# A change to a kernel

A Trainium2 kernel in raw Bass. Each change is traced through the code before it is run; then its result is given, and at the end why.

## The inputs

From the reference program:

~~~python
kernel_name = 'mk_adaln_d1_jaxref_r4_2ade34'
~~~

The reference program's inputs, by name, type and shape:

~~~text
L0_attn_x: float32 [2, 2048, 256]
L0_attn_qkv_w: float32 [768, 256]
L0_attn_out_w: float32 [256, 256]
L0_attn_hex_w: float32 [6, 256]
L0_attn_hamming_lambda_logit: float32 []
L0_attn_q6_w: float32 [6, 256]
L0_attn_transforms: float32 [7, 6, 6]
L0_attn_transform_weights: float32 [16, 7]
L0_attn_scale_logit: float32 []
L0_attn_sips_alpha: float32 [1]
L0_attn_sips_beta: float32 [1]
L0_ffn_rw1: float32 [256, 1024]
L0_ffn_rb1: float32 [1024]
L0_ffn_rw2: float32 [1024, 8]
L0_ffn_rb2: float32 [8]
L0_ffn_w1: float32 [8, 256, 1024]
L0_ffn_b1: float32 [8, 1024]
L0_ffn_w2: float32 [8, 1024, 256]
L0_ffn_b2: float32 [8, 256]
L0_c: float32 [2, 256]
L0_wmod: float32 [256, 1536]
~~~

## The kernel

This version passes the check below. Parts that the changes do not touch are left out, as marked.

~~~python
from contextlib import ExitStack
import concourse.bass as bass
from concourse import mybir
ACT = mybir.ActivationFunctionType
ALU = mybir.AluOpType
F32 = mybir.dt.float32
F32R = mybir.dt.float32r
U32 = mybir.dt.uint32
AX_X = mybir.AxisListType.X
ds = bass.ds
P = 128
B, T, D, H, HD, NT, HEX = 2, 2048, 256, 16, 16, 7, 6
NTOK = B * T
HID, E, TOPK = 1024, 8, 2
KC = D // P
BLK = 512
TPB = BLK // P
NBLK = T // BLK
NTILE = NTOK // P
HG = 4
NG = H // HG
NIT = B * NG
ROWS = 64
HROWS = 2 * HEX
BIAS_ROWS = 4 * HROWS + 2
VW = 32
# ... lines 27 to 31 left out
VOID = E * REGION
PAY = D + 4
DIFF_PROB, SECOND_PROB, FIRST_EXPERT, TOKEN = range(D, PAY)
LW = 32
N_RBLK = B * NBLK
assert TPB == 4
N_BLK = B * NBLK
BLOCKS = [(i // NBLK, i % NBLK) for i in range(N_BLK)]
# ... lines 40 to 55 left out
EARLY = 2
# ... lines 57 to 59 left out
PIECES = [(o, half) for o in PARTS for half in ((None,) if o in ("T0", "T1", "L") else (0, 1))]
LAST_CLOSE = FIRST[(N_BLK - 1) * NG - 1] - 7
CLOSES = {i: min(FIRST[i * NG - 1] - 7, LAST_CLOSE * (i - 1) // (N_BLK - EARLY)) for i in range(EARLY, N_BLK)}
OPENS = {i: CLOSES.get(i - 1, 1) for i in range(EARLY, N_BLK)}
SLOT = {0: [(1, "G", None)]}
taken = 0
for i in range(EARLY, N_BLK):
    for n, (o, half) in enumerate(PIECES):
        even = OPENS[i] + n * (CLOSES[i] - OPENS[i]) // len(PIECES)
        step = taken + (CLOSES[i] - OPENS[i] > len(PIECES)) if half == 1 else max(even, taken + 1)
# ... lines 70 to 95 left out
def build(nc, a, out):
    dram = {}
    def scratch(name, shape, dt=F32):
        dram[name] = nc.dram_tensor(name, shape, dt, kind="Internal").ap()
    scratch("q_split", (B * H * 4 * HD, T))
    scratch("k_split", (B * H * 4 * HD, T))
    scratch("u_split", (B * H * BIAS_ROWS, T))
    scratch("code_split", (B * 2 * 4 * HEX, T))
    scratch("v_rows", (B * T, H * VW))
    scratch("o_t", (NIT * P, T))
    scratch("x_rows", (VOID + P, PAY))
    with ExitStack() as ctx:
        modrow = ctx.enter_context(nc.sbuf_tensor("modrow", [P, B * 6 * D], F32))
        ident = ctx.enter_context(nc.sbuf_tensor("ident", [P, P], F32))
        scal = ctx.enter_context(nc.sbuf_tensor("scal", [P, 16], F32))
        rows_sb = ctx.enter_context(nc.sbuf_tensor("rows_sb", [P, NTILE * PAY], F32))
        x_back = ctx.enter_context(nc.semaphore("x_back"))
        with ExitStack() as c2:
# ... lines 114 to 121 stand in the diff
        tile_row = sb(ctx, "tile_row", [P, NET], U32)
        token_f = sb(ctx, "token_f", [P, NTILE + 1])
        all_ones = sb(ctx, "all_ones", [P, P])
        pad_base = sb(ctx, "pad_base", [P, E])
        tile_first = sb(ctx, "tile_first", [P, NET])
        blank = sb(ctx, "blank", [P, PAY])
        pad_row = sb(ctx, "pad_row", [P, E], U32)
        w2_in = ctx.enter_context(nc.semaphore("w2_in"))
        w2 = sb(ctx, "w2", [P, E * HID // P * D])
        with ExitStack() as c2:
            x1_stored = c2.enter_context(nc.semaphore("x1_stored"))
            rw1 = sb(c2, "rw1", [P, KC * HID])
            rw1_hi = sb(c2, "rw1_hi", [P, KC * HID], F32R)
            rw1_lo = sb(c2, "rw1_lo", [P, KC * HID], F32R)
            rw2 = sb(c2, "rw2", [P, HID // P, LW])
            rb1 = sb(c2, "rb1", [P, HID // P])
            rb2 = sb(c2, "rb2", [P, E])
            before = sb(c2, "before", [P, P])
            expert_iota = sb(c2, "expert_iota", [P, E])
            region_base = sb(c2, "region_base", [P, E])
            router_weights = (rw1_hi, rw1_lo, rw2, rb1, rb2, before, all_ones, expert_iota, region_base)
            stats2 = sb(c2, "stats2", [P, NTILE * 2])
            rstd2 = sb(c2, "rstd2", [P, NTILE])
            stage_output(nc, a, dram, modrow, ident, rows_sb, stats2, rstd2, token_f, blank, out,
                         rw1, router_weights, pad_base, tile_first, x_back, x1_stored)
            stage_router(nc, a, dram, modrow, ident, rows_sb, stats2, rstd2, token_f, blank, w2, w2_in, out,
                         router_weights, pad_base, tile_first, tile_expert, expert_f, tile_row, pad_row, x1_stored)
# ... lines 149 to 155 stand in the diff
        wmod = sb("wmod", [P, KC, 6 * D])
        c_t = sb("c_t", [P, KC, B])
        c_silu = sb("c_silu", [P, KC, B])
        c_wide = sb("c_wide", [P, KC, B, P])
# ... lines 160 to 168 stand in the diff
        tw_sum = sb("tw_sum", [HEX, H])
        lat_term = sb("lat_term", [HEX, H, HEX])
        mod_ps = ctx.enter_context(nc.psum_tensor("mod_ps", [P, B * 6 * D], F32))
        XQ = 4
        c_in, w_in, small_in = sem("c_in"), sem("w_in"), sem("small_in")
        x_in = [sem(f"x_in{q}") for q in range(XQ)]
        silu_done, wide_done, mod_done = sem("silu_done"), sem("wide_done"), sem("mod_done")
# ... lines 176 to 178 left out
        block = ctx.enter_context(nc.Block())
        def load_x(sp, q):
            n = NTILE // XQ
            sp.dma_start(x_sb[:, q * n * D:(q + 1) * n * D].rearrange("p (n d) -> p n d", d=D),
                         a["x"].rearrange("(n p) d -> p n d", p=P)[:, q * n:(q + 1) * n, :]).then_inc(x_in[q], 16)
        @block.sync
        def _(sp):
            sp.dma_start(c_t[:, :, :], a["c_t"].rearrange("(k p) b -> p k b", p=P)).then_inc(c_in, 16)
            sp.dma_start(ident[:, :], a["ident"]).then_inc(small_in, 16)
            sp.dma_start(scal[:, 0:4], a["scalars"].partition_broadcast(P)).then_inc(small_in, 16)
            sp.dma_start(trans[:, :, :], a["transforms"]).then_inc(small_in, 16)
            sp.dma_start(tw[:, :, :].rearrange("p h t -> p (h t)"),
                         a["transform_weights"].partition_broadcast(HEX)).then_inc(small_in, 16)
            load_x(sp, 0)
# ... lines 193 to 198 stand in the diff
            act.activation(c_silu[:, :, :], c_t[:, :, :], ACT.Silu).then_inc(silu_done, 1)
            act.wait_ge(small_in, 64)
            act.activation(scal[:, SIG_HAM:SIG_SCALE + 1], scal[:, HAM:SCALE + 1], ACT.Exp,
                           scale=-1.0).then_inc(exp_ready, 1)
            act.wait_ge(exp_in_ready, 1)
# ... lines 204 to 209 stand in the diff
            pe.wait_ge(wide_done, 1)
            for b in range(B):
                for n in range(3):
                    col = b * 6 * D + n * BLK
                    for k in range(KC):
                        mm = pe.matmul(mod_ps[:, col:col + BLK], c_wide[:, k, b, :],
                                       wmod[:, k, n * BLK:(n + 1) * BLK], start=(k == 0), stop=(k == KC - 1))
            mm.then_inc(mod_done, 1)
        @block.vector
        def _(dve):
            done = [0]
            def then_wait(ins):
                done[0] += 1
                ins.then_inc(chain, 1)
                dve.wait_ge(chain, done[0])
# ... lines 225 to 234 left out
            then_wait(dve.tensor_scalar(scal[:, SIG_HAM:SIG_SCALE + 1], scal[:, SIG_HAM:SIG_SCALE + 1],
                                        1.0, None, ALU.add))
            then_wait(dve.reciprocal(scal[:, SIG_HAM:SIG_SCALE + 1], scal[:, SIG_HAM:SIG_SCALE + 1]))
# ... lines 238 to 241 left out
            then_wait(dve.scalar_tensor_tensor(scal[:, ROOM:ROOM + 1], scal[:, ALPHA:ALPHA + 1], -1.0,
                                               scal[:, ALPHA:ALPHA + 1], ALU.mult, ALU.min))
            then_wait(dve.tensor_scalar(scal[:, ROOM:ROOM + 1], scal[:, ROOM:ROOM + 1], SAFE, None, ALU.add))
            then_wait(dve.tensor_reduce(tw_sum[:, :], tw[:, :, :], AX_X, ALU.add))
            then_wait(dve.reciprocal(tw_sum[:, :], tw_sum[:, :]))
            then_wait(dve.tensor_scalar(tw_sum[:, :], tw_sum[:, :], scal[0:HEX, LAT_SCALE:LAT_SCALE + 1], None,
# ... lines 248 to 252 left out
            for t in range(NT):
                dst = lat3 if t == 0 else lat_term[:, :, :]
                then_wait(dve.tensor_tensor(dst, trans[:, t:t + 1, :].broadcast_to([HEX, H, HEX]),
                                            tw[:, :, t:t + 1].broadcast_to([HEX, H, HEX]), ALU.mult))
                if t:
                    then_wait(dve.tensor_tensor(lat3, lat3, lat_term[:, :, :], ALU.add))
            for n in range(NTILE):
                if n % (NTILE // XQ) == 0:
                    dve.wait_ge(x_in[n // (NTILE // XQ)], 16)
# ... lines 262 to 266 left out
            dve.tensor_scalar(rstd[:, :], stats[:, :].rearrange("p (n s) -> p n s", s=2)[:, :, 1], EPS, None,
                              ALU.add).then_inc(var_ready, 1)
            dve.wait_ge(std_ready, 1)
            then_wait(dve.reciprocal(rstd[:, :], rstd[:, :]))
            dve.scalar_tensor_tensor(shift[:, :], stats[:, :].rearrange("p (n s) -> p n s", s=2)[:, :, 0], -1.0,
                                     rstd[:, :], ALU.mult, ALU.mult)
            dve.wait_ge(mod_done, 1)
# ... lines 274 to 293 stand in the diff
        sem = lambda n: ctx.enter_context(nc.semaphore(n))
        k_st = sb("k_st", [P, 2, HG // 2, T], F32R)
        q_mv = sb("q_mv", [P, 2, HG // 2, BLK], F32R)
        w_st = sb("w_st", [P, B, T], F32R)
        u_mv = sb("u_mv", [P, 2, HG // 2, BLK], F32R)
# ... lines 299 to 316 stand in the diff
        code = sb("code", [HROWS, BLK])
        w_hi = sb("w_hi", [HROWS, BLK], F32R)
        w_lo = sb("w_lo", [HROWS, BLK], F32R)
        soft = sb("soft", [HROWS, BLK])
        s_hi = sb("s_hi", [HROWS, BLK], F32R)
        s_lo = sb("s_lo", [HROWS, BLK], F32R)
        soft_abs = sb("soft_abs", [HROWS, BLK])
        l_f = sb("l_f", [H * HEX, BLK])
        l_hi = sb("l_hi", [H * HEX, BLK], F32R)
        l_lo = sb("l_lo", [H * HEX, BLK], F32R)
        lat_abs = sb("lat_abs", [H * HEX, BLK])
# ... lines 328 to 340 stand in the diff
            sem("w_ready"), sem("s_ready"), sem("code_used"), sem("soft_abs_ready"), sem("lo_ready"),
            sem("lat_ready"), sem("lat_abs_ready"), sem("g_ready"))
        dve_chain, pool_chain = sem("dve_chain"), sem("pool_chain")
        st_qk = [sem(f"st_qk{m}") for m in range(4)]
# ... lines 345 to 354 left out
        block = ctx.enter_context(nc.Block())
# ... lines 356 to 397 left out
        def _(sp):
            def load_rows(i):
                b, c = BLOCKS[i]
                if i >= 2:
                    sp.wait_ge(h_ready, TPB * (i - 1))
                row = b * T + c * BLK
                sp.dma_start(x_blk[:, i % 2, :, :], a["x"][row:row + BLK, :].rearrange("(t p) d -> p t d", p=P)
                             ).then_inc(x_in[i % 2], 16)
# ... lines 406 to 409 left out
            def store(i, o):
# ... lines 411 to 433 left out
                elif o == "V1":
                    sp.wait_ge(emptied, EMPTIED[i, "V1"])
                    row = b * T + c * BLK
# ... lines 437 to 443 left out
            def heads(name, n, i, g, cols):
                row = (BLOCKS[i][0] * H + g * HG) * n
                return dram[name][row:row + HG * n, cols]
            def load_keys(it):
# ... lines 448 to 453 left out
                seen, own = slice(0, (c + 1) * BLK), slice(c * BLK, (c + 1) * BLK)
# ... lines 455 to 471 left out
            def load_values(it):
# ... lines 473 to 477 left out
                sp.dma_start(v_sb[:, it % 2, 0:(c + 1) * TPB, :],
                             dram["v_rows"][b * T:b * T + (c + 1) * BLK, g * (HG * VW):(g + 1) * (HG * VW)
                                            ].rearrange("(n p) v -> p n v", p=P)).then_inc(values_in[it % 2], 16)
            def load_codes(i):
                b, c = BLOCKS[i]
                n = 2 * 4 * HEX
# ... lines 484 to 486 left out
                for z in range(2):
                    sp.dma_start(w_st[z * ROWS:z * ROWS + n, b, c * BLK:(c + 1) * BLK].bitcast(F32),
                                 dram["code_split"][b * n:(b + 1) * n, c * BLK:(c + 1) * BLK]).then_inc(codes_in, 16)
            def store_out(it):
                i, g = ITERS[it]
                b, c = BLOCKS[i]
                row = (b * NG + g) * P
# ... lines 494 to 505 stand in the diff
            store(0, "V1")
            sp.wait_ge(pad_ready, 1)
            load_codes(0)
            store(0, "G")
            load_bias(0)
            load_values(0)
            load_rows(2)
# ... lines 513 to 517 left out
            load_rows(3)
            for s in range(NSTEP):
# ... lines 520 to 531 left out
                if s == ROWS_FREE:
# ... lines 533 to 536 left out
                    sp.dma_start(rows_sb[:, :].rearrange("p (n d) -> p n d", d=PAY)[:, :, 0:D],
                                 a["x"].rearrange("(n p) d -> p n d", p=P)).then_inc(x_back, 16)
# ... lines 539 to 546 left out
            def then_wait(ins):
                done[0] += 1
                ins.then_inc(pool_chain, 1)
                pool.wait_ge(pool_chain, done[0])
# ... lines 551 to 623 left out
        def _(pe):
            def project(i, o, half=None):
# ... lines 626 to 629 left out
                if o[0] == "T":
                    k = int(o[1])
                    for t in range(TPB):
                        pe.wait_ge(h_ready, TPB * i + t + 1)
                        mm = pe.transpose(bank[:, t * P:(t + 1) * P], h[:, t, k * P:(k + 1) * P], ident[:, :])
                elif o == "C":
                    pe.wait_ge(emptied, EMPTIED[i, "T1"])
                    for k in halves:
                        mm = pe.matmul(bank[0:HROWS, :], wcode[:, k, :], h_t[:, k, :],
                                       start=(k == 0), stop=(k == KC - 1))
                elif o[0] == "Q":
                    m = int(o[1])
                    for k in halves:
                        mm = pe.matmul(bank, wqkv[:, k, m * P:(m + 1) * P], h_t[:, k, :],
                                       start=(k == 0), stop=(k == KC - 1))
                elif o == "L":
                    pe.wait_ge(code_ready, i + 1)
                    mm = pe.matmul(bank[0:H * HEX, :], lattice[:, :], code[0:HEX, :], start=True, stop=True)
                elif o[0] == "V":
                    for n in halves:
                        t = 2 * int(o[1]) + n
                        for k in range(KC):
                            mm = pe.matmul(bank[:, n * D:(n + 1) * D], h_t[:, k, t * P:(t + 1) * P],
                                           wqkv[:, k, 2 * D:3 * D], start=(k == 0), stop=(k == KC - 1))
                elif o == "G":
                    if 0 in halves:
                        pe.wait_ge(lat_abs_ready, i + 1)
                        mm = pe.matmul(bank[0:H, :], head_sum[:, :], lat_abs[:, :], start=True, stop=False)
                    if 1 in halves:
                        pe.wait_ge(soft_abs_ready, i + 1)
                        mm = pe.matmul(bank[0:H, :], soft_sum[:, :], soft_abs[:, :], start=False, stop=True)
# ... lines 661 to 669 left out
            def raw_scores(s):
# ... lines 671 to 676 left out
                for kt, column, query, width in pieces:
                    for hd in range(HG):
                        row = hd % 2 * ROWS
                        mm = pe.matmul(raw_ps[:, hd, column:column + width],
# ... lines 681 to 683 left out
            def bilinear(s, pair):
# ... lines 685 to 690 left out
                for hd in pair:
                    row = hd % 2 * ROWS
                    if HG * s + hd >= 2:
                        pe.wait_ge(sum_ready, HG * s + hd - 1)
                    for kt, column, query, width in pieces:
                        mm = pe.matmul(bil_ps[:, hd % 2, column:column + width],
# ... lines 697 to 700 left out
            def weighted_values(s):
# ... lines 702 to 711 left out
                for kt, column, query, width in pieces:
                    for hd in range(HG):
                        mm = pe.matmul(o_ps[hd * VW:(hd + 1) * VW, query:query + width],
# ... lines 715 to 788 left out
            def then_wait(ins):
                done[0] += 1
                ins.then_inc(dve_chain, 1)
                dve.wait_ge(dve_chain, done[0])
# ... lines 793 to 863 left out
def skewed(eng, total, lag, unroll, emit):
    peeled = -(-lag // unroll) * unroll
    for m in range(peeled):
        emit(m, m, lambda k: 0 <= m - k < total)
    with eng.Fori(peeled // unroll, total // unroll) as i:
        for u in range(unroll):
            emit(i * unroll + u, u, lambda k: True)
    for m in range(total, total + lag):
        emit(m, m, lambda k: 0 <= m - k < total)
def stage_output(nc, a, dram, modrow, ident, rows_sb, stats2, rstd2, token_f, blank, out, rw1, router_weights,
                 pad_base, tile_first, x_back, x1_stored):
    with ExitStack() as ctx:
        sb = lambda n, s, dt=F32: ctx.enter_context(nc.sbuf_tensor(n, s, dt))
        ps = lambda n, s: ctx.enter_context(nc.psum_tensor(n, s, F32))
        sem = lambda n: ctx.enter_context(nc.semaphore(n))
        OB = 4
        wo = sb("wo", [P, KC, D])
        o_t = sb("o_t_sb", [P, OB, NG, P])
        rden = sb("rden", [P, H])
# ... lines 883 to 888 stand in the diff
        proj_ps = ps("proj_ps", [P, 2, BLK])
        waited = sem("o_waited")
        rw_in, rw2_zeroed, rw1_split = sem("rw_in"), sem("rw2_zeroed"), sem("rw1_split")
        rw1_hi, rw1_lo, rw2, rb1, rb2, before, all_ones, expert_iota, region_base = router_weights
# ... lines 893 to 898 left out
        block = ctx.enter_context(nc.Block())
# ... lines 900 to 944 left out
        def _(pe):
# ... lines 946 to 949 left out
            def step(m, u, active):
# ... lines 951 to 964 left out
                if active(2):
# ... lines 966 to 968 left out
                    for k in range(KC):
                        mm = pe.matmul(proj_ps[:, p, 0:D], attn_t[:, p, k * P:(k + 1) * P], wo[:, k, :],
                                       start=(k == 0), stop=(k == KC - 1))
                    mm.then_inc(proj_mm, 1)
            skewed(pe, NTILE, 2, OB, step)
        @block.scalar
        def _(act):
            act.sem_inc(attn_t_ready, ATT_0)
            with act.Fori(0, NTILE // 2) as i:
                for p in range(2):
# ... lines 979 to 981 left out
                    act.activation(attn_t[:, p, :], a_tr_ps[:, p, 0:D], ACT.Copy).then_inc(attn_t_ready, 1)
# ... lines 983 to 985 left out
        def _(pool):
            pool.sem_inc(x1_ready, X1_0)
            pool.memset(rw2[:, :, :], 0.0).then_inc(rw2_zeroed, 1)
            pool.wait_ge(x_back, 16)
            with pool.Fori(0, NTILE) as n:
                pool.wait_ge(gated_ready, n + (GATED_0 + 1))
                x1 = rows_sb[:, ds(n * PAY, D)]
                pool.tensor_tensor(x1, x1, gated[:, :], ALU.add).then_inc(x1_ready, 1)
            pool.wait_ge(rw_in, 160)
            pool.tensor_copy(rw1_hi[:, :], rw1[:, :]).then_inc(rw1_split, 1)
            pool.wait_ge(rw1_split, 1)
            pool.tensor_tensor(rw1_lo[:, :], rw1[:, :], rw1_hi[:, :].bitcast(F32), ALU.subtract)
        @block.vector
        def _(dve):
# ... lines 1000 to 1005 stand in the diff
            dve.tensor_copy(blank[:, TOKEN:PAY], token_f[:, NTILE:NTILE + 1]).then_inc(blank_ready, 1)
            def step(m, u, active):
                if active(0):
                    heads = o_tr_ps[:, u % 2, :].rearrange("p (h v) -> p h v", v=VW)
# ... lines 1010 to 1014 left out
                    dve.tensor_tensor(attn[:, u % 2, :].rearrange("p (h d) -> p h d", d=HD), heads[:, :, 0:HD],
                                      rden[:, :].rearrange("p (h o) -> p h o", o=1).broadcast_to([P, H, HD]),
                                      ALU.mult).then_inc(attn_ready, 1)
                if active(2):
# ... lines 1019 to 1021 left out
                    gate = modrow[:, ds(n // (NBLK * TPB) * (6 * D) + 2 * D, D)]
                    dve.tensor_tensor(gated[:, :], proj_ps[:, u % 2, 0:D], gate, ALU.mult).then_inc(gated_ready, 1)
                if active(3):
                    n = m - 3
                    dve.wait_ge(x1_ready, n + (X1_0 + 1))
                    dve.bn_stats(bn[:, ds(n * 6, 6)], rows_sb[:, ds(n * PAY, D)]).then_inc(stats_ready, 1)
# ... lines 1028 to 1034 left out
            dve.tensor_scalar(rstd2[:, :], pairs[:, :, 1], EPS, None, ALU.add).then_inc(var_ready, 1)
# ... lines 1036 to 1039 left out
def stage_router(nc, a, dram, modrow, ident, rows_sb, stats2, rstd2, token_f, blank, w2, w2_in, out,
                 router_weights, pad_base, tile_first, tile_expert, expert_f, tile_row, pad_row, x1_stored):
    with ExitStack() as ctx:
        sb = lambda n, s, dt=F32: ctx.enter_context(nc.sbuf_tensor(n, s, dt))
        ps = lambda n, s: ctx.enter_context(nc.psum_tensor(n, s, F32))
        sem = lambda n: ctx.enter_context(nc.semaphore(n))
        HC = HID // P
        SLOTS = TPB * TOPK
        rw1_hi, rw1_lo, rw2, rb1, rb2, before, all_ones, expert_iota, region_base = router_weights
        xn = sb("xn2", [P, 2, D])
        h2_blk = sb("h2_blk", [P, 2, TPB, D])
        h2_hi = sb("h2_hi", [P, 2, KC, BLK], F32R)
        h2_lo = sb("h2_lo", [P, 2, KC, BLK], F32R)
        act_t = sb("act_t", [P, 2, HC, BLK])
        log_sb = sb("log_sb", [P, P])
# ... lines 1055 to 1061 left out
        both = sb("r_both", [P, TPB, E])
        seen = sb("seen", [P, TPB + 1, E])
        row = sb("r_row", [P, TPB, E])
# ... lines 1065 to 1067 left out
        HB = 3
        tr_ps = ps("tr_ps", [P, KC, BLK])
        hid_ps = ps("hid_ps", [P, HB, BLK])
        log_ps = ps("log_ps", [P, BLK])
        lgt_ps = ps("lgt_ps", [P, BLK])
        rank_ps = ps("rank_ps", [P, BLK])
# ... lines 1074 to 1084 left out
        ln_step, h2_ready, tr_mm, h2_t_step, hid_mm, act_ready, log_mm, log_ready, lgt_mm = (
            sem("ln_step"), sem("h2_ready"), sem("tr_mm"), sem("h2_t_step"), sem("hid_mm"), sem("act_ready"),
            sem("log_mm"), sem("log_ready"), sem("lgt_mm"))
        logit_diff_ready, prob_ready = sem("logit_diff_ready"), sem("prob_ready")
        logit_ready, top_ready, index_ready, seen_ready, rank_step, rank_mm, row_step, place_ready = (
            sem("logit_ready"), sem("top_ready"), sem("index_ready"), sem("seen_ready"), sem("rank_step"),
            sem("rank_mm"), sem("row_step"), sem("place_ready"))
        block = ctx.enter_context(nc.Block())
        H2T_0, ACT_0, LOG_0, HIDM_0, LOGM_0, TR_0, H2K_0, H2_0, PL_0 = 2, HC, 1, 2 * HC, 2, 2, 2, 1, 1
        N_RANK = TPB + 4
        N_ROW = 4
        bank_before = lambda hc: hc - HB if hc >= HB else max(
            h for h in range(HC) if h % HB == hc % HB) - HC
        def block_rows(m):
            return rows_sb[:, ds(m * (TPB * PAY), TPB * PAY)].rearrange("p (t d) -> p t d", d=PAY)
        @block.sync
        def _(sp):
            w2v = w2[:, :].rearrange("p (e c n) -> p e c n", e=E, c=HID // P)
            for e in range(E):
                sp.dma_start(w2v[:, e], a["w2"][e].rearrange("(c p) n -> p c n", p=P)).then_inc(w2_in, 16)
            sp.wait_ge(pads_ready, 1)
            for e in range(E):
                row = sp.value_load(pad_row[0:1, e:e + 1], min_val=0, max_val=VOID)
                sp.dma_start(dram["x_rows"][ds(row, P), :], blank[:, :]).then_inc(pads_stored, 16)
            sp.wait_ge(pads_stored, 16 * E)
# ... lines 1110 to 1125 stand in the diff
                    pe.wait_ge(log_ready, n + LOG_0)
                    for hc in range(HC):
                        for t in range(TPB):
                            mm = pe.matmul(log_ps[t * LW:(t + 1) * LW, 0:P], rw2[:, hc, :],
                                           act_t[:, p, hc, t * P:(t + 1) * P],
                                           start=(hc == 0), stop=(hc == HC - 1))
                    mm.then_inc(log_mm, 1)
                if active(1):
                    n, p = m - 1, (u - 1) % 2
                    pe.wait_ge(h2_ready, n * TPB + (TPB + H2_0))
                    pe.wait_ge(h2_t_step, n * 2 + H2T_0)
                    for t in range(TPB):
                        for k in range(KC):
# ... lines 1139 to 1159 stand in the diff
                      ).then_inc(sums_mm, 1)
        @block.scalar
        def _(act):
            act.sem_inc(act_ready, ACT_0)
# ... lines 1164 to 1171 stand in the diff
                    act.wait_ge(log_mm, n + (LOGM_0 - 1))
                    for hc in range(HC):
                        act.wait_ge(hid_mm, n * HC + (hc + 1 + HIDM_0))
                        act.activation(act_t[:, p, hc, :], hid_ps[:, hc % HB, :], ACT.Silu,
                                       bias=rb1[:, hc:hc + 1]).then_inc(act_ready, 1)
# ... lines 1177 to 1183 stand in the diff
                pool.wait_ge(h2_kept, n + 1 + H2K_0)
                pool.wait_ge(place_ready, n + 1 + PL_0)
                for t in range(TPB):
                    for s in range(TOPK):
                        tile = n * TPB + t
                        j = tile * TOPK + s
                        pool.indirect_dma_start(dram["x_rows"],
                                                bass.IndirectOffsetOnAxis(ap=place[:, j:j + 1], axis=0),
                                                rows_sb[:, tile * PAY:(tile + 1) * PAY], None).then_inc(scattered, 16)
            pool.wait_ge(scattered, 16 * NTILE * TOPK)
        @block.vector
        def _(dve):
            def place_rows(n):
                dve.wait_ge(rank_mm, n + 1)
                dve.tensor_tensor(row[:, :, :], rank_ps[:, 0:TPB * E].rearrange("p (t e) -> p t e", e=E),
                                  region_base[:, :].rearrange("p (o e) -> p o e", o=1).broadcast_to([P, TPB, E]),
                                  ALU.add).then_inc(row_step, 1)
                dve.wait_ge(row_step, n * N_ROW + 1)
                for s in range(TOPK):
                    dve.tensor_tensor(picked[:, :, s, :], hot[:, :, s, :], row[:, :, :], ALU.mult
                                      ).then_inc(row_step, 1)
                dve.wait_ge(row_step, n * N_ROW + 3)
                dve.wait_ge(place_ready, n + PL_0)
                dve.sem_inc(waited, 1)
                dve.tensor_reduce(place_f[:, :], picked[:, :, :, :].rearrange("p t s e -> p (t s) e"), AX_X,
                                  ALU.add).then_inc(row_step, 1)
                dve.wait_ge(prob_ready, n + 1)
                dve.wait_ge(h2_kept, n + (H2K_0 + 1))
                dve.sem_inc(waited, 1)
                rows = block_rows(n)
                dve.tensor_copy(rows[:, :, DIFF_PROB], prob_diff[:, :])
                dve.tensor_scalar(rows[:, :, SECOND_PROB], prob_diff[:, :], -0.5, 0.5, ALU.mult, ALU.add)
                dve.tensor_copy(rows[:, :, FIRST_EXPERT], index_f[:, :, 0])
                dve.wait_ge(row_step, n * N_ROW + 4)
                dve.tensor_copy(place[:, ds(n * SLOTS, SLOTS)], place_f[:, :]).then_inc(place_ready, 1)
            def choose(n):
                dve.wait_ge(lgt_mm, n + 1)
                dve.tensor_tensor(logits[:, :, :], lgt_ps[:, 0:P].rearrange("p (t e) -> p t e", e=LW)[:, :, 0:E],
                                  rb2[:, :].rearrange("p (o e) -> p o e", o=1).broadcast_to([P, TPB, E]),
                                  ALU.add).then_inc(logit_ready, 1)
                dve.wait_ge(logit_ready, n + 1)
                dve.sem_inc(waited, 1)
                for t in range(TPB):
                    dve.max(top8[:, t, :], logits[:, t, :]).then_inc(top_ready, 1)
                dve.wait_ge(top_ready, n * TPB + TPB)
                dve.sem_inc(waited, 1)
                for t in range(TPB):
                    dve.max_index(index8[:, t, :], top8[:, t, :], logits[:, t, :]).then_inc(index_ready, 1)
                dve.wait_ge(index_ready, n * TPB + TPB)
                dve.tensor_tensor(logit_diff[:, :], top8[:, :, 0], top8[:, :, 1], ALU.subtract
                                  ).then_inc(logit_diff_ready, 1)
                dve.tensor_copy(index_f[:, :, :], index8[:, :, 0:TOPK]).then_inc(rank_step, 1)
                dve.wait_ge(rank_step, n * N_RANK + 1)
                dve.tensor_tensor(hot[:, :, :, :].rearrange("p t s e -> p (t s) e"),
                                  index_f[:, :, :].rearrange("p t (s o) -> p (t s) o", o=1
                                                             ).broadcast_to([P, SLOTS, E]),
                                  expert_iota[:, :].rearrange("p (o e) -> p o e", o=1).broadcast_to([P, SLOTS, E]),
                                  ALU.is_equal).then_inc(rank_step, 1)
                dve.tensor_copy(seen[:, 0, :], seen[:, TPB, :]).then_inc(rank_step, 1)
                dve.wait_ge(rank_step, n * N_RANK + 3)
                dve.tensor_tensor(both[:, :, :], hot[:, :, 0, :], hot[:, :, 1, :], ALU.add).then_inc(rank_step, 1)
                for t in range(TPB):
                    dve.wait_ge(rank_step, n * N_RANK + (4 + t))
                    dve.tensor_tensor(seen[:, t + 1, :], seen[:, t, :], both[:, t, :], ALU.add
                                      ).then_inc(rank_step, 1)
            def normalise(m, u):
                dve.wait_ge(tr_mm, m + (TR_0 - 1))
                dve.wait_ge(h2_kept, m + (H2K_0 - 1))
                for t in range(TPB):
                    tile = m * TPB + t
                    mod = m // NBLK * (6 * D)
                    dve.tensor_scalar(xn[:, 0, :], rows_sb[:, ds(tile * PAY, D)], rstd2[:, ds(tile, 1)],
                                      stats2[:, ds(tile * 2, 1)], ALU.mult, ALU.add).then_inc(ln_step, 1)
                    dve.wait_ge(ln_step, tile * 2 + 1)
                    dve.wait_ge(h2_ready, tile + H2_0)
                    dve.tensor_tensor(xn[:, 1, :], xn[:, 0, :], modrow[:, ds(mod + 4 * D, D)],
                                      ALU.mult).then_inc(ln_step, 1)
                    dve.wait_ge(ln_step, tile * 2 + 2)
# ... lines 1262 to 1271 stand in the diff
                    dve.tensor_copy(log_sb[:, :], log_ps[:, 0:P]).then_inc(log_ready, 1)
                if active(1):
                    n, p = m - 1, (u - 1) % 2
                    dve.wait_ge(tr_mm, n + (TR_0 + 1))
                    dve.wait_ge(hid_mm, n * HC + (HIDM_0 - HC))
                    dve.tensor_copy(h2_hi[:, p, :, :], tr_ps[:, :, :]).then_inc(h2_t_step, 1)
# ... lines 1278 to 1283 stand in the diff
            dve.sem_inc(h2_t_step, H2T_0)
            dve.sem_inc(log_ready, LOG_0)
            dve.sem_inc(place_ready, PL_0)
# ... lines 1287 to 1293 stand in the diff
                ins.then_inc(chain, 1)
                dve.wait_ge(chain, done[0])
            wide = lambda ap, shape: ap.broadcast_to(shape)
            dve.wait_ge(sums_mm, 1)
            dve.tensor_tensor(pad_row[:, :], rank_ps[:, TPB * E:TPB * E + E], pad_base[:, :], ALU.add
                              ).then_inc(pads_ready, 1)
            then_wait(dve.tensor_scalar(count[:, :], rank_ps[:, TPB * E:TPB * E + E], float(P - 1), None, ALU.add))
# ... lines 1301 to 1312 left out
            then_wait(dve.tensor_scalar(tile_first[:, :], tile_first[:, :], float(P), None, ALU.mult))
# ... lines 1314 to 1316 left out
            then_wait(dve.tensor_reduce(expert_f[:, :], passed[:, :, :], AX_X, ALU.add))
            then_wait(dve.tensor_scalar(expert_f[:, :], expert_f[:, :], float(E - 1), None, ALU.min))
            dve.tensor_copy(tile_expert[:, :], expert_f[:, :])
            then_wait(dve.tensor_scalar(skipped[:, :], padded[:, :], -1.0, float(REGION), ALU.mult, ALU.add))
# ... lines 1321 to 1323 left out
            then_wait(dve.tensor_reduce(row_f[:, :], passed[:, :, :], AX_X, ALU.add))
            then_wait(dve.tensor_tensor(row_f[:, :], row_f[:, :], tile_first[:, :], ALU.add))
            dve.tensor_scalar(tile_row[:, :], row_f[:, :], float(VOID), None, ALU.min)
def stage_experts(nc, a, dram, modrow, ident, tile_expert, expert_f, tile_row, w2, w2_in,
                  out):
    with ExitStack() as ctx:
        sb = lambda n, s, dt=F32: ctx.enter_context(nc.sbuf_tensor(n, s, dt))
        ps = lambda n, s: ctx.enter_context(nc.psum_tensor(n, s, F32))
        sem = lambda n: ctx.enter_context(nc.semaphore(n))
        HC = HID // P
# ... lines 1334 to 1342 left out
        gate = sb("gate2", [P, D])
# ... lines 1344 to 1362 left out
        def _(sp):
            def step(m, u, active):
                if active(0):
# ... lines 1366 to 1368 left out
                    row = sp.value_load(tile_row[0:1, ds(m, 1)], min_val=0, max_val=VOID)
# ... lines 1370 to 1388 left out
        def _(pe):
# ... lines 1390 to 1392 left out
            def step(m, u, active):
# ... lines 1394 to 1400 left out
                if active(1):
# ... lines 1402 to 1405 left out
                    for hc in range(HC):
                        for k in range(KC):
                            mm = pe.matmul(fc1_ps[:, p, hc * P:(hc + 1) * P], w1[:, q, k, hc * P:(hc + 1) * P],
                                           rows_t[:, p, k * P:(k + 1) * P], start=(k == 0), stop=(k == KC - 1))
                    mm.then_inc(fc1_mm, 1)
                if active(2):
# ... lines 1412 to 1417 left out
                    for hc in range(HC):
                        mm = pe.matmul(fc2_ps[:, p, 0:D], hid_t[:, p, hc * P:(hc + 1) * P],
# ... lines 1420 to 1423 left out
        def _(act):
# ... lines 1425 to 1428 left out
            def step(m, u, active):
                if active(1):
# ... lines 1431 to 1434 left out
                    for hc in range(HC):
                        cols = slice(hc * P, (hc + 1) * P)
# ... lines 1437 to 1441 left out
        def _(dve):
# ... lines 1443 to 1446 left out
            gates = [modrow[:, (6 * b + 5) * D:(6 * b + 6) * D] for b in range(B)]
# ... lines 1448 to 1451 left out
            def step(m, u, active):
# ... lines 1453 to 1489 left out
def kernel(**inputs):
# ... lines 1491 to 1494 left out
    flat = np.ascontiguousarray
# ... lines 1496 to 1532 left out
~~~

## The check

Each version is built for the chip and then run in the instruction-level simulator with its race detector on. The run must end, and the outputs must be finite and agree with the reference within bounds. A version can fail by a data race, a semaphore race, a deadlock, NaN or inf, wrong values, a read of memory that it has not written, or a refusal by the build. The simulator fills memory that was never written with NaN and refuses most reads of bytes that still belong to an earlier tile.

## Change 1, to the kernel above

~~~diff
--- before.py
+++ after.py
@@ -114,8 +114,13 @@
             rstd = c2.enter_context(nc.sbuf_tensor("rstd", [P, NTILE], F32))
             shift = c2.enter_context(nc.sbuf_tensor("shift", [P, NTILE], F32))
             lattice = c2.enter_context(nc.sbuf_tensor("lattice", [HEX, H * HEX], F32))
-            stage_modulation(nc, a, modrow, ident, scal, shift, rstd, lattice)
-            stage_front(nc, a, dram, modrow, ident, scal, shift, rstd, lattice, rows_sb, x_back)
+            head_sum = c2.enter_context(nc.sbuf_tensor("head_sum", [H * HEX, H], F32))
+            soft_sum = c2.enter_context(nc.sbuf_tensor("soft_sum", [HROWS, H], F32))
+            p_in = c2.enter_context(nc.semaphore("p_in"))
+            x_in = [c2.enter_context(nc.semaphore(f"xb_in{p}")) for p in range(2)]
+            front = (head_sum, soft_sum, p_in, x_in)
+            stage_modulation(nc, a, modrow, ident, scal, shift, rstd, lattice, rows_sb, front)
+            stage_front(nc, a, dram, modrow, ident, scal, shift, rstd, lattice, rows_sb, x_back, front)
         sb = lambda scope, n, shape, dt=F32: scope.enter_context(nc.sbuf_tensor(n, shape, dt))
         tile_expert = sb(ctx, "tile_expert", [P, NET], U32)
         expert_f = sb(ctx, "expert_f", [P, NET])
@@ -149,7 +154,20 @@
         stage_experts(nc, a, dram, modrow, ident, tile_expert, expert_f, tile_row, w2, w2_in,
                       out)
 HAM, SCALE, ALPHA, BETA, SIG_HAM, SIG_SCALE, HALF_LAM, LAT_SCALE, INV_BETA, ROOM = range(10)
-def stage_modulation(nc, a, modrow, ident, scal, shift, rstd, lattice):
+def borrowed(rows_sb):
+    used = [0]
+    def borrow(n):
+        used[0] += n
+        return rows_sb[:, used[0] - n:used[0]]
+    wqkv = borrow(KC * 3 * D).rearrange("p (k n) -> p k n", k=KC)
+    wcode = borrow(KC * HROWS).rearrange("p (k n) -> p k n", k=KC)
+    x_blk = borrow(2 * TPB * D).rearrange("p (q t d) -> p q t d", q=2, t=TPB)
+    xn = borrow(2 * D).rearrange("p (q d) -> p q d", q=2)
+    h = borrow(TPB * D).rearrange("p (t d) -> p t d", t=TPB)
+    h_t = borrow(KC * BLK).rearrange("p (k t) -> p k t", k=KC)
+    v_st = borrow(TPB * H * VW).rearrange("p (t h v) -> p t h v", t=TPB, h=H)
+    return wqkv, wcode, x_blk, xn, h, h_t, v_st
+def stage_modulation(nc, a, modrow, ident, scal, shift, rstd, lattice, rows_sb, front):
     with ExitStack() as ctx:
         sb = lambda n, s, dt=F32: ctx.enter_context(nc.sbuf_tensor(n, s, dt))
         sem = lambda n: ctx.enter_context(nc.semaphore(n))
@@ -160,9 +178,6 @@
         bn = sb("bn", [P, NTILE, 6])
         x_sb = sb("x_sb", [P, NTILE * D])
         stats = sb("stats", [P, NTILE * 2])
-        gate = sb("gate", [P, D])
-        gate_abs = sb("gate_abs", [P, D])
-        gate_sign = sb("gate_sign", [P, D])
         trans = sb("trans", [HEX, NT, HEX])
         tw = sb("tw", [HEX, H, NT])
         tw_max = sb("tw_max", [HEX, H])
@@ -193,6 +208,17 @@
             sp.dma_start(wmod[:, :, :], a["wmod"].rearrange("(k p) n -> p k n", p=P)).then_inc(w_in, 16)
             for q in range(1, XQ):
                 load_x(sp, q)
+            head_sum, soft_sum, p_in, xb_in = front
+            wqkv, wcode, x_blk = borrowed(rows_sb)[:3]
+            for i in range(EARLY):
+                row = BLOCKS[i][0] * T + BLOCKS[i][1] * BLK
+                sp.dma_start(x_blk[:, i, :, :], a["x"][row:row + BLK, :].rearrange("(t p) d -> p t d", p=P)
+                             ).then_inc(xb_in[i], 16)
+                if i == 0:
+                    sp.dma_start(wcode[:, :, :], a["code_wt"].rearrange("(k p) n -> p k n", p=P)).then_inc(p_in, 16)
+                    sp.dma_start(wqkv[:, :, :], a["qkv_wt"].rearrange("(k p) n -> p k n", p=P)).then_inc(p_in, 16)
+                    sp.dma_start(head_sum[:, :], a["head_sum"]).then_inc(p_in, 16)
+                    sp.dma_start(soft_sum[:, :], a["soft_sum"]).then_inc(p_in, 16)
         @block.scalar
         def _(act):
             act.wait_ge(c_in, 16)
@@ -204,6 +230,11 @@
             act.activation(tw[:, :, :], tw[:, :, :], ACT.Exp, scale=2.0).then_inc(exp_ready, 1)
             act.wait_ge(var_ready, 1)
             act.activation(rstd[:, :], rstd[:, :], ACT.Sqrt).then_inc(std_ready, 1)
+            act.wait_ge(mod_done, 1)
+            for b in range(B):
+                for part in (0, 2, 3, 5):
+                    cols = slice((b * 6 + part) * D, (b * 6 + part + 1) * D)
+                    act.activation(modrow[:, cols], mod_ps[:, cols], ACT.Copy)
         @block.tensor
         def _(pe):
             pe.wait_ge(w_in, 16)
@@ -274,20 +305,9 @@
             for b in range(B):
                 for part in range(6):
                     cols = slice((b * 6 + part) * D, (b * 6 + part + 1) * D)
-                    if part % 3 == 0:
-                        dve.tensor_copy(modrow[:, cols], mod_ps[:, cols])
-                    elif part % 3 == 1:
+                    if part % 3 == 1:
                         dve.tensor_scalar(modrow[:, cols], mod_ps[:, cols], 1.0, None, ALU.add)
-                    else:
-                        then_wait(dve.tensor_copy(gate[:, :], mod_ps[:, cols]))
-                        then_wait(dve.scalar_tensor_tensor(gate_abs[:, :], gate[:, :], -1.0, gate[:, :],
-                                                           ALU.mult, ALU.max))
-                        then_wait(dve.tensor_scalar(gate_abs[:, :], gate_abs[:, :], 0.25, None, ALU.max))
-                        then_wait(dve.tensor_scalar(gate_sign[:, :], mod_ps[:, cols], 0.0, 2.0,
-                                                    ALU.is_ge, ALU.mult))
-                        then_wait(dve.scalar_tensor_tensor(modrow[:, cols], gate_sign[:, :], -1.0,
-                                                           gate_abs[:, :], ALU.add, ALU.mult))
-def stage_front(nc, a, dram, modrow, ident, scal, shift, rstd, lattice, rows_sb, x_back):
+def stage_front(nc, a, dram, modrow, ident, scal, shift, rstd, lattice, rows_sb, x_back, front):
     with ExitStack() as ctx:
         sb = lambda n, s, dt=F32: ctx.enter_context(nc.sbuf_tensor(n, s, dt))
         ps = lambda n, s: ctx.enter_context(nc.psum_tensor(n, s, F32))
@@ -299,18 +319,8 @@
         v_sb = sb("v_sb", [P, 2, T // P, HG * VW])
         probs = sb("probs", [P, NBUF, HG, BLK])
         o_sb = sb("o_sb", [P, 2, BLK])
-        used = [0]
-        def borrow(n):
-            used[0] += n
-            return rows_sb[:, used[0] - n:used[0]]
-        wqkv = borrow(KC * 3 * D).rearrange("p (k n) -> p k n", k=KC)
-        wcode = borrow(KC * HROWS).rearrange("p (k n) -> p k n", k=KC)
-        head_sum = sb("head_sum", [H * HEX, H])
-        soft_sum = sb("soft_sum", [HROWS, H])
-        x_blk = borrow(2 * TPB * D).rearrange("p (q t d) -> p q t d", q=2, t=TPB)
-        xn = borrow(2 * D).rearrange("p (q d) -> p q d", q=2)
-        h = borrow(TPB * D).rearrange("p (t d) -> p t d", t=TPB)
-        h_t = borrow(KC * BLK).rearrange("p (k t) -> p k t", k=KC)
+        head_sum, soft_sum, p_in, x_in = front
+        wqkv, wcode, x_blk, xn, h, h_t, v_st = borrowed(rows_sb)
         qk_f = sb("qk_f", [P, BLK])
         qk_hi = sb("qk_hi", [P, 4, BLK], F32R)
         qk_lo = sb("qk_lo", [P, 4, BLK], F32R)
@@ -328,13 +338,11 @@
         guard = sb("guard", [H, BLK])
         g_hi = sb("g_hi", [H, BLK], F32R)
         g_lo = sb("g_lo", [H, BLK], F32R)
-        v_st = borrow(TPB * H * VW).rearrange("p (t h v) -> p t h v", t=TPB, h=H)
         raw_ps = ps("raw_ps", [P, HG, BLK])
         bil_ps = ps("bil_ps", [P, 2, BLK])
         o_ps = ps("o_ps", [P, BLK])
         part_ps = ps("part_ps", [P, BLK])
-        p_in, pad_ready, ones_ready = sem("p_in"), sem("pad_ready"), sem("ones_ready")
-        x_in = [sem(f"xb_in{p}") for p in range(2)]
+        pad_ready, ones_ready = sem("pad_ready"), sem("ones_ready")
         h_ready, part_mm, emptied, code_ready, hi_ready = (
             sem("h_ready"), sem("part_mm"), sem("emptied"), sem("code_ready"), sem("hi_ready"))
         w_ready, s_ready, code_used, soft_abs_ready, lo_ready, lat_ready, lat_abs_ready, g_ready = (
@@ -494,12 +502,6 @@
                 sp.wait_ge(o_ready, it + 1)
                 sp.dma_start(dram["o_t"][row:row + P, c * BLK:(c + 1) * BLK], o_sb[:, it % 2, :]
                              ).then_inc(o_stored[it % 2], 16)
-            load_rows(0)
-            sp.dma_start(wcode[:, :, :], a["code_wt"].rearrange("(k p) n -> p k n", p=P)).then_inc(p_in, 16)
-            sp.dma_start(wqkv[:, :, :], a["qkv_wt"].rearrange("(k p) n -> p k n", p=P)).then_inc(p_in, 16)
-            sp.dma_start(head_sum[:, :], a["head_sum"]).then_inc(p_in, 16)
-            sp.dma_start(soft_sum[:, :], a["soft_sum"]).then_inc(p_in, 16)
-            load_rows(1)
             for o in ("Q0", "Q1", "C", "L"):
                 store(0, o)
             load_keys(0)
@@ -883,6 +885,9 @@
         attn = sb("attn", [P, 2, D])
         attn_t = sb("attn_t", [P, 2, D])
         gated = sb("gated", [P, D])
+        gate_abs = sb("gate_abs", [P, B * 2, D])
+        gate_sign = sb("gate_sign", [P, B * 2, D])
+        gate_step = sem("gate_step")
         bn = sb("bn2", [P, NTILE * 6])
         o_tr_ps = ps("o_tr_ps", [P, 2, BLK])
         a_tr_ps = ps("a_tr_ps", [P, 2, BLK])
@@ -1000,6 +1005,15 @@
             dve.sem_inc(attn_ready, ATTN_0)
             dve.sem_inc(gated_ready, GATED_0)
             dve.memset(blank[:, :], 0.0).then_inc(blank_ready, 1)
+            gates = modrow[:, :].rearrange("p (g s d) -> p g s d", s=3, d=D)[:, :, 2, :]
+            dve.scalar_tensor_tensor(gate_abs[:, :, :], gates, -1.0, gates, ALU.mult, ALU.max).then_inc(gate_step, 1)
+            dve.tensor_scalar(gate_sign[:, :, :], gates, 0.0, 2.0, ALU.is_ge, ALU.mult)
+            dve.wait_ge(gate_step, 1)
+            dve.tensor_scalar(gate_abs[:, :, :], gate_abs[:, :, :], 0.25, None, ALU.max).then_inc(gate_step, 1)
+            dve.wait_ge(gate_step, 2)
+            dve.scalar_tensor_tensor(gates, gate_sign[:, :, :], -1.0, gate_abs[:, :, :], ALU.add, ALU.mult
+                                     ).then_inc(gate_step, 1)
+            dve.wait_ge(gate_step, 3)
             dve.wait_ge(x_back, 16)
             dve.wait_ge(t_in, 16)
             dve.wait_ge(blank_ready, 1)
@@ -1110,16 +1124,6 @@
         @block.tensor
         def _(pe):
             def step(m, u, active):
-                if active(4):
-                    pe.wait_ge(log_ready, m - 4 + (LOG_0 + 1))
-                    pe.transpose(lgt_ps[:, 0:P], log_sb[:, :], ident[:, :]).then_inc(lgt_mm, 1)
-                if active(5):
-                    n = m - 5
-                    pe.wait_ge(rank_step, n * N_RANK + N_RANK)
-                    flat = lambda t: t.rearrange("p t e -> p (t e)")
-                    pe.matmul(rank_ps[:, 0:TPB * E], before[:, :], flat(both[:, :, :]), start=True, stop=False)
-                    pe.matmul(rank_ps[:, 0:TPB * E], all_ones[:, :], flat(seen[:, 0:TPB, :]),
-                              start=False, stop=True).then_inc(rank_mm, 1)
                 if active(3):
                     n, p = m - 3, (u - 3) % 2
                     pe.wait_ge(act_ready, n * HC + (HC + ACT_0))
@@ -1139,21 +1143,35 @@
                             tr = pe.transpose(tr_ps[:, k, t * P:(t + 1) * P],
                                               h2_blk[:, p, t, k * P:(k + 1) * P], ident[:, :])
                     tr.then_inc(tr_mm, 1)
+                if active(3):
+                    pe.wait_ge(log_ready, m - 3 + (LOG_0 + 1))
+                    pe.transpose(lgt_ps[:, 0:P], log_sb[:, :], ident[:, :]).then_inc(lgt_mm, 1)
                 if active(2):
-                    n, p = m - 2, u % 2
+                    hidden(m - 2, u % 2, range(HC // 2))
+                if active(3):
+                    n = m - 3
+                    pe.wait_ge(rank_step, n * N_RANK + N_RANK)
+                    flat = lambda t: t.rearrange("p t e -> p (t e)")
+                    pe.matmul(rank_ps[:, 0:TPB * E], before[:, :], flat(both[:, :, :]), start=True, stop=False)
+                    pe.matmul(rank_ps[:, 0:TPB * E], all_ones[:, :], flat(seen[:, 0:TPB, :]),
+                              start=False, stop=True).then_inc(rank_mm, 1)
+                if active(2):
+                    hidden(m - 2, u % 2, range(HC // 2, HC))
+            def hidden(n, p, chunks):
+                if chunks[0] == 0:
                     pe.wait_ge(h2_t_step, n * 2 + (H2T_0 + 2))
-                    for hc in range(HC):
-                        pe.wait_ge(act_ready, n * HC + (bank_before(hc) + 1 + ACT_0))
-                        terms = [(w, x, k) for w, x in ((rw1_hi, h2_hi), (rw1_hi, h2_lo), (rw1_lo, h2_hi))
-                                 for k in range(KC)]
-                        for j, (w, x, k) in enumerate(terms):
-                            mm = pe.matmul(hid_ps[:, hc % HB, :], w[:, k * HID + hc * P:k * HID + (hc + 1) * P],
-                                           x[:, p, k, :], start=(j == 0), stop=(j == len(terms) - 1))
-                        mm.then_inc(hid_mm, 1)
+                for hc in chunks:
+                    pe.wait_ge(act_ready, n * HC + (bank_before(hc) + 1 + ACT_0))
+                    terms = [(w, x, k) for w, x in ((rw1_hi, h2_hi), (rw1_hi, h2_lo), (rw1_lo, h2_hi))
+                             for k in range(KC)]
+                    for j, (w, x, k) in enumerate(terms):
+                        mm = pe.matmul(hid_ps[:, hc % HB, :], w[:, k * HID + hc * P:k * HID + (hc + 1) * P],
+                                       x[:, p, k, :], start=(j == 0), stop=(j == len(terms) - 1))
+                    mm.then_inc(hid_mm, 1)
             pe.sem_inc(log_mm, LOGM_0)
             pe.sem_inc(tr_mm, TR_0)
             pe.sem_inc(hid_mm, HIDM_0)
-            skewed(pe, N_RBLK, 5, 2, step)
+            skewed(pe, N_RBLK, 3, 2, step)
             pe.wait_ge(place_ready, N_RBLK + PL_0)
             pe.wait_ge(rank_step, N_RBLK * N_RANK)
             pe.matmul(rank_ps[:, TPB * E:TPB * E + E], all_ones[:, :], seen[:, TPB, :], start=True, stop=True
@@ -1164,8 +1182,8 @@
             act.sem_inc(h2_kept, H2K_0)
             act.wait_ge(x1_stored, 16 * (NTILE // 4))
             def step(m, u, active):
-                if active(5):
-                    act.wait_ge(logit_diff_ready, m - 5 + 1)
+                if active(3):
+                    act.wait_ge(logit_diff_ready, m - 3 + 1)
                     act.activation(prob_diff[:, :], logit_diff[:, :], ACT.Tanh, scale=0.5).then_inc(prob_ready, 1)
                 if active(2):
                     n, p = m - 2, u % 2
@@ -1177,7 +1195,7 @@
                 if active(0):
                     act.wait_ge(h2_ready, m * TPB + (TPB + H2_0))
                     act.activation(block_rows(m)[:, :, 0:D], h2_blk[:, u % 2, :, :], ACT.Copy).then_inc(h2_kept, 1)
-            skewed(act, N_RBLK, 5, 2, step)
+            skewed(act, N_RBLK, 3, 2, step)
         @block.gpsimd
         def _(pool):
             for n in range(N_RBLK):
@@ -1262,10 +1280,6 @@
                     dve.tensor_tensor(h2_blk[:, u % 2, t, :], xn[:, 1, :], modrow[:, ds(mod + 3 * D, D)],
                                       ALU.add).then_inc(h2_ready, 1)
             def step(m, u, active):
-                if active(5):
-                    place_rows(m - 5)
-                if active(4):
-                    choose(m - 4)
                 if active(3):
                     n = m - 3
                     dve.wait_ge(log_mm, n + (LOGM_0 + 1))
@@ -1278,6 +1292,9 @@
                     dve.wait_ge(h2_t_step, n * 2 + (H2T_0 + 1))
                     dve.tensor_tensor(h2_lo[:, p, :, :], tr_ps[:, :, :], h2_hi[:, p, :, :].bitcast(F32),
                                       ALU.subtract).then_inc(h2_t_step, 1)
+                if active(3):
+                    choose(m - 3)
+                    place_rows(m - 3)
                 if active(0):
                     normalise(m, u)
             dve.sem_inc(h2_ready, H2_0)
@@ -1287,7 +1304,7 @@
             dve.memset(seen[:, :, :], 0.0).then_inc(seen_ready, 1)
             dve.tensor_copy(rows_sb[:, :].rearrange("p (n d) -> p n d", d=PAY)[:, :, TOKEN], token_f[:, 0:NTILE])
             dve.wait_ge(seen_ready, 1)
-            skewed(dve, N_RBLK, 5, 2, step)
+            skewed(dve, N_RBLK, 3, 2, step)
             done = [0]
             def then_wait(ins):
                 done[0] += 1
~~~

### Trace

**Step 1. Hunks in order.**
- Kernel body: `head_sum`, `soft_sum`, `p_in` and the two `xb_in` semaphores move out to `c2` and pass as `front`.
- `borrowed(rows_sb)`: the slicing of `rows_sb` becomes a function.
- Modulation: `gate`, `gate_abs`, `gate_sign` go.
- Modulation sync: two `x_blk` loads and four weight loads are added.
- Modulation scalar and vector: ACT copies parts 0, 2, 3, 5 of `mod_ps`; DVE keeps parts 1, 4.
- Front: takes its names from `front` and `borrowed`; six DMAs are removed.
- Output: `gate_abs`, `gate_sign` `[P, 4, 256]`, `gate_step`; the gate clamp runs on DVE.
- Router PE, ACT, DVE: lag 5 becomes 3; `hidden` is split in halves; `choose` and `place_rows` follow the h2 split.

**Step 2. Do the early DMAs land in the right bytes?** Offsets in `borrowed`: wqkv 0..1536, wcode 24 more to 1560, x_blk 2048 to 3608, xn 512 to 4120, h 1024 to 5144, h_t 1024 to 6168, v_st 4·16·32 = 2048 to 8216. `rows_sb` has 32·260 = 8320 columns. The order matches the old borrow calls, so both stages name the same columns. No other printed modulation line touches `rows_sb`, which lives in the outer scope. Both views agree.

**Step 3. Are semaphore counts kept?** `p_in` gets 4·16 = 64 as before, `xb_in[0]` and `xb_in[1]` 16 each. `load_rows(2)` still waits `h_ready, TPB * (i - 1)` = 4 and then adds 16 to `x_in[0]`. Block 0's h tiles come from x_blk slot 0, so the first 16 has been consumed by then. The front's waits on `p_in` and `x_in` are on omitted lines, but the totals they can see are unchanged. The semaphores and `head_sum`, `soft_sum` live in `c2`, past the modulation scope, so nothing is released under a DMA in flight. In modulation the local `x_in` list is not shadowed, because the unpack uses `xb_in`.

**Step 4. Do ACT and DVE collide on `modrow` or `mod_ps`?** ACT writes parts 0, 2, 3, 5 and DVE parts 1, 4, so the SBUF columns are disjoint and all twelve parts are written. Both engines wait `mod_done, 1`, after PE's last matmul. In `mod_ps` a part is 256 fp32, so two parts share a 2 KiB bank: 0 and 1 in bank 0, 4 and 5 in bank 2, and likewise 3 and 5 for b = 1. After Sqrt, ACT goes to part 0; DVE does a reciprocal and `shift`, then part 1. Nothing orders these reads. The Trainium skill's PSUM page says ScalarE and VectorE reads of one bank and quadrant in the same cycle raise `PSUM_COLLISION`, reads against reads included. On the chip this is a true hazard. As a data race it has no write: disjoint columns, read by both. Whether the check counts read against read is not settled by the printed text. This stays open.

**Step 5. Is the gate value intact?** The view `(g s d)` with s=3 at index 2 gives parts 2 and 5 of both batches, matching the old `part % 3 == 2`. The formulas match: max(-g, g), max with 0.25, (g>=0)·2, then (sign-1)·abs. `gate_abs` is waited at `gate_step` 1 and 2. `gate_sign` carries no increment; its reader runs after `wait_ge(gate_step, 2)`, and the later abs maximum on the same in-order engine stands between. The Trainium skill's VectorE page says one intervening DVE op removes the stale read. The in-place write of `gates` comes after both readers. Then `wait_ge(gate_step, 3)` precedes the `gate` use in `step`. The other printed reader is stage_experts' `gates`, a later stage. Values agree with the old ones.

**Step 6. Space.** Output grows by 8 KiB. The visible large items are w2 64 KiB, rows_sb 32.5, rw1 and its splits 24, modrow 12, o_t 8, plus about 22 KiB of gates and small tiles: near 165 KiB of roughly 208. Closed.

**Step 7. Can the router deadlock?** `skewed` with lag 3, unroll 2: peeled 4, loop m = 4..7, tail 8, 9, 10.
Take m = 5. PE: log of block 2 needs all `act_ready` of block 2, made by ACT at m = 4. Transposes of block 4 need normalise(4) and h2_t of block 3, both DVE m = 4. `lgt` of block 2 needs `log_ready` 4, the DVE copy first in m = 5. `hidden(3, first half)` needs `h2_t_step` 10, real 8, DVE m = 4. For hc = 3 it needs act_ready 24+0+1+8 = 33, real 25: ACT's first Silu of block 3, which follows ACT's tanh of block 2.
That tanh needs `logit_diff_ready` 3 from choose(2), which needs only the `lgt` already issued ahead of `hidden`. Rank of block 2 needs `rank_step` 24, also choose(2). place_rows(2) waits `rank_mm` 3 and `prob_ready` 3, both reachable.
DVE's h2 split for block 4 waits hid_mm 32+8 = 40, real 24: blocks 0..2, PE m = 4. No cycle.

**Step 8. First and last trips.** At m = 3, tanh(0) waits 1 from choose(0); PE log(0) waits `act_ready` 16, real 8, from ACT m = 2. At m = 10 only k = 3 is active: log(7), lgt(7), rank(7), choose(7), place_rows(7). The tail wait `place_ready, N_RBLK + PL_0` = 9 is reached. `hidden` is defined before `skewed` calls `step`.

**Step 9. Are buffers reused too early?** `log_sb` for n is written after choose(n-1) waited `lgt_mm`. `lgt_ps` for n is written after `log_ready` n+2, which follows choose(n-1)'s read. `both` and `seen` are rewritten by choose(n+1) after place_rows(n) waited `rank_mm`. `rank_ps` for n+1 waits choose(n+1)'s `rank_step`, after place_rows(n) read it. `logit_diff` and `prob_diff`: place_rows(n) waits `prob_ready` n+1 before choose(n+1), and tanh(n+1) waits on that choose. `act_t` reuse for block m-2 waits `log_mm` m-1, real m-3, covering block m-4. Every single-buffered tile has its guard.

**Step 10. PSUM groups.** rank's start/stop pair sits between two `hidden` halves but in its own bank; each `hidden` chunk is a complete group in one bank of `hid_ps`. Neither the rank group nor a `hidden` group shares its bank with another open group.

**Step 11. Weighing.** The router schedule, early loads and gate clamp close. The riskiest access is ACT and DVE reading the same `mod_ps` banks after `wait_ge(mod_done, 1)`; it is unordered, but both sides only read, after the closing wait on PE's writes. The forecast is a pass, with a bank conflict report as the main alternative.

Verdict before the run: it passes the check (chance of passing: 66 in 100).

### Result

The version failed with a data race.

~~~text
PsumBankConflict: PSUM bank conflict (core 0): DVE READ(mod_ps) and the earlier Activation READ(mod_ps) both use PSUM bank 0, partitions 0-31, and nothing orders them: the earlier instruction is Activation instruction #5 and engine DVE is only synchronized with Activation instructions through #4.
Prior Instruction I-79 : ACT Activation wait:S[mod_done]>=1 out=[dt.float32@modrow_set:[[3072, 128], [1, 256]]] in=[dt.float32@mod_ps_set:[[3072, 128], [1, 256]], 0, 1, 0] func=ActivationFunctionType.Copy 
Current Instruction I-233 : DVE TensorScalarPtr wait:S[mod_done]>=1 out=[dt.float32@modrow_set+256:[[3072, 128], [1, 256]]] in=[dt.float32@mod_ps_set+256:[[3072, 128], [1, 256]], 1] op0=AluOpType.add reverse0=False op1=AluOpType.bypass reverse1=False apply_transpose=False is_tensor_scalar_addr=False is_scalar_tensor_tensor=False is_tensor_tensor_scan=False negate_second_output=False 
~~~

## Trying a fix

Step 4 already found it: Activation #5 (I-79) reads part 0 and DVE I-233 reads part 1 (offset 256) of `mod_ps` in bank 0, ordered only through #4. The split needs whole banks, so ACT keeps parts 2 and 3 alone, which also clears banks 2, 3 and 5.

~~~diff
--- before.py
+++ after.py
@@ -233,5 +233,5 @@
             act.wait_ge(mod_done, 1)
             for b in range(B):
-                for part in (0, 2, 3, 5):
+                for part in (2, 3):
                     cols = slice((b * 6 + part) * D, (b * 6 + part + 1) * D)
                     act.activation(modrow[:, cols], mod_ps[:, cols], ACT.Copy)
@@ -306,5 +306,7 @@
                 for part in range(6):
                     cols = slice((b * 6 + part) * D, (b * 6 + part + 1) * D)
-                    if part % 3 == 1:
+                    if part in (0, 5):
+                        dve.tensor_copy(modrow[:, cols], mod_ps[:, cols])
+                    elif part % 3 == 1:
                         dve.tensor_scalar(modrow[:, cols], mod_ps[:, cols], 1.0, None, ALU.add)
 def stage_front(nc, a, dram, modrow, ident, scal, shift, rstd, lattice, rows_sb, x_back, front):
~~~

ACT now reads banks 1 and 4 only, DVE banks 0, 2, 3 and 5; both still wait for `mod_done`. All twelve parts are written once, and no semaphore count or buffer changes. The remaining risk is a second fault behind the first, in the early loads, the gate clamp or the router with lag 3. The traced guards there hold, so a pass is likely. Chance of passing: 85 in 100.

The patched version passed the check.

The run confirms that giving ACT banks 1 and 4 and DVE the other four banks of `mod_ps` clears the report; the patched version was not run on a chip. The patch cures the fault and adds no order. It gives up part of the move to ACT: parts 0 and 5 of both batches are copied by DVE again, so ACT makes four copies, not eight. No run tested bank 0 apart from banks 2, 3 and 5.

## Why change 1 failed

The rule goes by bank and 32-partition quadrant, so different columns do not matter. It comes from the message and from the Trainium skill's PSUM page, where such colliding reads return mostly wrong data. A chip is harmed whenever the two reads overlap; nothing printed prevents that. Before the change DVE alone read `mod_ps` here, so one queue held all these reads.

The trace in hindsight. Step 4 found the exact pair, the shared bank and the missing order, and even quoted the rule "reads against reads included". It then wrote "As a data race it has no write" and "Whether the check counts read against read is not settled by the printed text". That left room for a detector that needs a write, and the page's rule has no exception for two reads.

Step 11 weighed it the same way with "both sides only read, after the closing wait on PE's writes": that wait says nothing between the two readers. An unordered pair already established should have outranked every check that closed. Both loops, each behind `wait_ge(mod_done, 1)`, and the 256-column slices showed it before the run.

The early loads, the gate clamp and the lag of 3 stayed in the patched version, which passed, so no second fault was hidden behind the first in this check.

To carry over. When part of a PSUM evacuation moves from VectorE to ScalarE, map each engine's slices to 2 KiB banks and require an order wherever two engines touch one bank and quadrant, even if both only read disjoint columns.
